# A change to a kernel

A Trainium2 kernel in raw Bass. Each change is traced through the code before it is run; then its result is given, and at the end why.

## The inputs

From the reference program:

~~~python
kernel_name = 'mk_adaln_attn_ffn_d2_seqx_r8_344e35'
~~~

The reference program's inputs, by name, type and shape:

~~~text
x: float32 [8, 128, 128]
cond_1024: float32 [8, 128]
L0_cond_router_W: float32 [256, 8]
L0_cond_router_bias: float32 [8]
L0_cond_w1: float32 [128, 256]
L0_cond_w3: float32 [128, 256]
L0_cond_w2: float32 [256, 128]
L0_cond_W1e: float32 [8, 128, 128]
L0_cond_W2e: float32 [8, 128, 128]
L0_attn_Win_f: float32 [512, 128]
L0_attn_convw_f: float32 [256, 4]
L0_attn_convb_f: float32 [256]
L0_attn_Wx_f: float32 [72, 256]
L0_attn_Wdt_f: float32 [256, 8]
L0_attn_bdt_f: float32 [256]
L0_attn_Alog_f: float32 [256, 32]
L0_attn_Dp_f: float32 [256]
L0_attn_Wout_f: float32 [128, 256]
L0_attn_ln_g_f: float32 [128]
L0_attn_ln_b_f: float32 [128]
L0_attn_Win_b: float32 [512, 128]
L0_attn_convw_b: float32 [256, 4]
L0_attn_convb_b: float32 [256]
L0_attn_Wx_b: float32 [72, 256]
L0_attn_Wdt_b: float32 [256, 8]
L0_attn_bdt_b: float32 [256]
L0_attn_Alog_b: float32 [256, 32]
L0_attn_Dp_b: float32 [256]
L0_attn_Wout_b: float32 [128, 256]
L0_attn_ln_g_b: float32 [128]
L0_attn_ln_b_b: float32 [128]
L0_attn_Wfuse: float32 [128, 256]
L0_attn_bfuse: float32 [128]
L0_cond2_Wx: float32 [128, 128]
L0_cond2_Wh: float32 [128, 128]
L0_cond2_b: float32 [128]
L0_ffn_weight: float32 [128, 128]
L1_cond_Wx: float32 [128, 512]
L1_cond_Wh: float32 [128, 512]
L1_cond_b: float32 [512]
L1_attn_Wr: float32 [128, 128]
L1_attn_Wk: float32 [128, 128]
L1_attn_Wv: float32 [128, 128]
L1_attn_Wo: float32 [128, 128]
L1_attn_decay: float32 [128]
L1_attn_ln_w: float32 [128]
L1_cond2_W1: float32 [128, 128]
L1_cond2_b1: float32 [128]
L1_cond2_W2: float32 [128, 128]
L1_cond2_b2: float32 [128]
L1_ffn_Wr: float32 [128, 8]
L1_ffn_router_bias: float32 [8]
L1_ffn_Wg: float32 [4, 128, 64]
L1_ffn_Wu: float32 [4, 128, 64]
L1_ffn_Wd: float32 [4, 64, 128]
L1_ffn_conv_w: float32 [4, 1, 128]
L1_ffn_conv_b: float32 [128]
~~~

## The kernel

This version passes the check below. Parts that the changes do not touch are left out, as marked.

~~~python
from contextlib import ExitStack
import concourse.bass as bass
from concourse import mybir
F32 = mybir.dt.float32
BF16 = mybir.dt.bfloat16
F16 = mybir.dt.float16
U32 = mybir.dt.uint32
ALU = mybir.AluOpType
ACT = mybir.ActivationFunctionType
AX_X = mybir.AxisListType.X
B, T, D = 8, 128, 128
N = B * T
HALF = N // 2
HB = B // 2
DI, NS, DC, DR = 256, 32, 4, 8
HS, E = 256, 8
G4 = 4
CH = 8
NCH = T // CH
CHB = CH * B
PT = 16
PW, PIECES = PT * B, T // PT
BD = 2 * NS + DR
SLOTS = 32
LIFT = 2.0 ** 14
PASSES, ALL = 4, 4 * NS
LN2 = 0.6931471805599453
FAR = 1.0e24
def columns(parts):
    at, place = 0, {}
    for name, width in parts:
        place[name] = (at, at + width)
        at += width
    return place, at
MAMBA = [("WinuT", DI), ("WinzT", DI), ("taps", DC * DI), ("WxBD", 2 * BD), ("WxC", 2 * 3 * NS), ("WdtP", DI),
         ("WoutT", 2 * D), ("Alog", 2 * NS), ("convb", 2), ("bdt", 2), ("Dp", 2), ("ln_g", 1), ("ln_b", 1)]
PACK0, W0 = columns([("xT", N), ("condT", B), ("RWx", E), ("RWt", E), ("rbias", E), ("decay", 1),
                     ("w1", HS), ("w3", HS), ("w2", HS), ("W1e", E * 128), ("W2e", E * 128)])
# ... lines 39 to 43 left out
CONF, WF = columns([("iota8", E), ("ident", 128), ("mean", 128), ("iotat", T), ("gate_lift", 1)])
CONB, WB = columns([("identb", 128), ("pick8", E * 128), ("less_mid", 3 * NS), ("less_lo", 3 * NS), ("pick46", 128),
                    ("gate_rows", G4 * CHB), ("pickpair", 256), ("pick32", NS * 128)])
def build(nc, pack0, pack1, conf, conb, rows, out):
    ctx = ExitStack()
    with ctx:
        scopes = [ctx]
        def sb(name, shape, dt=F32):
            return scopes[-1].enter_context(nc.sbuf_tensor(name, shape, dt))
        def sem(name):
            return ctx.enter_context(nc.semaphore(name))
        p0 = sb("p0", [128, W0])
        p1 = sb("p1", [128, W1])
        cf = sb("cf", [128, WF])
        cb = sb("cb", [128, WB], BF16)
        PS = ctx.enter_context(nc.psum_tensor("PS", [128, 8, 512], F32))
        def w(name):
            for src, place in ((p0, PACK0), (p1, PACK1), (cf, CONF), (cb, CONB)):
                if name in place:
                    a, b = place[name]
                    return src[:, a:b]
            raise KeyError(name)
        xT = w("xT")
        condT = w("condT")
        ident = w("ident")
        meanw = w("mean")
        pick32 = w("pick32")
        PADT = DC - 1 + T
# ... lines 72 to 85 left out
        wrest = sb("wrest", [128, 4 * D])
# ... lines 87 to 96 left out
        class Router:
            def __init__(self, name):
# ... lines 99 to 117 left out
                self.gates = sem(name + "_gates")
            def act(self, eng, bank):
                eng.wait_ge(self.logits, 1)
                eng.activation(self.s[:, :, :], PS[:, bank, 0:8 * E].rearrange("p (t e) -> p t e", e=E),
                               ACT.Sigmoid).then_inc(self.scored, 1)
            def dve(self, eng, bias, bank, multiply, consts):
                done = [0]
                def after(ins):
                    done[0] += 1
                    ins.then_inc(self.step, 1)
                    eng.wait_ge(self.step, done[0])
# ... lines 129 to 164 left out
                multiply(2)
                eng.wait_ge(self.turned, 1)
                eng.tensor_copy(self.gT[:, :], PS[0:3 * E, bank, :].bitcast(BF16)).then_inc(self.gates, 1)
            def pe_turn(self, eng, bank):
                n = 1 + 8 + 8 + 7 + 5 + 1 + 4
                eng.wait_ge(self.step, n)
                turned = PS[0:3 * E, bank, :].bitcast(BF16)
                for t in range(8):
                    mm = eng.transpose(turned[:, t * 128:(t + 1) * 128], self.parts[:, t, :], w("identb"))
                mm.then_inc(self.turned, 1)
        loads = ("tokens", "routing", "shared", "experts", "consts", "weights", "picks")
        loaded = {name: sem("loaded_" + name) for name in loads}
# ... lines 177 to 202 left out
        dt_ = sb("dt", [128, 2, 2, HALF])
        dtu = sb("dtu", [128, 2, 2, HALF])
# ... lines 205 to 207 left out
        dtr = sb("dtr", [BD, HALF])
# ... lines 209 to 216 left out
        YB, CB, XB, AB = (0, 1), 2, 3, (4, 6)
        rows_out = sem("rows_out")
        f_u, f_th, f_v, f_uc, f_zp, f_tz, f_z, f_bc, f_dtr, f_part, f_sub, f_dtp, f_spv, f_abs, f_e, f_ln, f_q, \
            f_dt, f_dtu, f_far = (sem("front_" + n) for n in (
                "u", "th", "v", "uc", "zp", "tz", "z", "bc", "dtr", "part", "sub", "dtp", "spv", "abs", "e", "ln", "q",
                "dt", "dtu", "far"))
        f_rest, f_max = sem("front_rest"), sem("front_max")
        k_yz, k_o, k_sq, k_cen, k_var, k_rstd, k_n, k_fuse, k_x1 = (
            sem("back_" + n) for n in ("yz", "o", "sq", "cen", "var", "rstd", "n", "fuse", "x1"))
        k_turn, k_back = sem("back_turned"), sem("back_by_channel")
        def seqs(ap):
            return ap.rearrange("p (b t) -> p b t", t=T)
        def col(name, d, i):
            a = PACK1[name + "_" + "fb"[d]][0] + i
            return p1[:, a:a + 1]
        def pos(eng, s, v):
            if v > 0:
                eng.wait_ge(s, v)
        def turn_bank(cf, m):
            if cf != 0:
                return PS[:, XB, :]
            return PS[:, 1 if 5 <= m < 9 or m in (13, 15) or m >= 19 else 0, :]
        def side_pe(eng, m, cb, cf):
            X = turn_bank(cf, m)
            if cf is not None:
                th, d = divmod(cf, 2)
                tag = "fb"[d]
                if m < 2 * DC + 1 and m != DC:
# ... lines 245 to 249 left out
                    elif m == 0:
                        eng.wait_ge(f_part, 3 * cf)
                        pos(eng, k_rstd, 2 * (cf - 2))
                        pos(eng, k_x1, (cf - 2) // 2)
                        eng.wait_ge(m_rev if d else m_in, th + 1)
                        eng.wait_ge(m_in, 2)
                    elif k == 0 and cf == 0:
# ... lines 257 to 275 left out
                elif m in (10, 11, 19, 20):
# ... lines 277 to 280 left out
                    elif m == 19:
                        eng.wait_ge(f_z, 2 * cf + (2 if cf else 1))
                    mm = eng.matmul(X[0:width, :], w(name + tag)[:, h * width:(h + 1) * width], uc[:, cf % 2, h, :],
                                    start=(h == 0), stop=(h == 1), skip_group_check=True)
                    if h:
                        mm.then_inc(f_bc, 1)
                elif m in (21, 22):
                    i = m - 21
                    eng.wait_ge(f_part, 3 * cf + i + 1)
                    eng.matmul(X[0:96, :], w(("less_mid", "less_lo")[i])[0:96, :], bc3[:, cf % 2, :],
                               start=False, stop=True, skip_group_check=True).then_inc(f_sub, 1)
                elif m in (13, 14):
                    h = m - 13
                    if h == 0 or cf == 0:
                        eng.wait_ge(f_dtr, cf + 1)
                    else:
                        eng.wait_ge(f_spv, 2 * cf + 1)
                    eng.matmul(X, w("WdtP_" + tag)[0:BD, h * 128:(h + 1) * 128], dtr[:, :], start=True,
                               stop=True).then_inc(f_dtp, 1)
            if cb is not None:
                if m in (23, 24):
                    h = m - 23
                    if h == 0:
                        eng.wait_ge(k_yz, 2 * cb + 2)
                        if cf is not None:
                            eng.wait_ge(f_part, 3 * cf + 3)
                        else:
                            eng.wait_ge(f_part, 12)
                            eng.wait_ge(k_rstd, 2 * cb)
                            eng.wait_ge(k_x1, cb // 2)
                    else:
# ... lines 312 to 321 left out
                    mm.then_inc(k_o, 1)
                elif m == 26:
                    eng.wait_ge(k_sq, cb + 1)
                    eng.wait_ge(k_cen, cb + 1)
                    eng.matmul(X, meanw, sq[:, :], start=True, stop=True).then_inc(k_var, 1)
                elif m == 30 and cb % 2 == 1:
                    eng.wait_ge(k_rstd, 2 * cb + 1)
                    for i in range(2):
                        eng.wait_ge(k_n, cb + i)
                        mm = eng.matmul(X, WfG[:, i, :], lnout[i][:, :], start=(i == 0), stop=(i == 1))
                    mm.then_inc(k_fuse, 1)
        def side_act(eng, m, cb, cf):
            X = turn_bank(cf, m)
            if cf is not None:
# ... lines 336 to 338 left out
                elif m in (3, 8):
                    h = (m - 3) // 5
                    eng.wait_ge(f_u, 2 * cf + h + 1)
                    pos(eng, f_z, 2 * cf - 1 + h)
                    eng.activation(th_[:, h, :], X, ACT.Tanh, scale=0.5, bias=cbh[:, d, h:h + 1]).then_inc(f_th, 1)
                    eng.wait_ge(f_th, 2 * cf + h + 1)
                    eng.activation(th_[:, h, :], th_[:, h, :], ACT.Identity, bias=eps[:, 2:3]).then_inc(f_v, 1)
                elif m in (15, 17):
                    h = (m - 15) // 2
                    eng.wait_ge(f_zp, 2 * cf + h + 1)
                    eng.wait_ge(f_uc, 2 * cf + h + 1)
                    eng.activation(th_[:, h, :], X, ACT.Tanh, scale=0.5).then_inc(f_tz, 1)
                    if cf == 0 and h:
                        eng.preload_act_table_set("natural_log_exp_and_others")
                elif m in (11, 20):
                    which = (m - 11) // 9
                    eng.wait_ge(f_bc, 2 * cf + which + 1)
                    if which == 0:
                        pos(eng, f_dtp, 2 * cf)
                        pos(eng, rows_out, 16 * cf)
                        eng.activation(dtr[:, :], X[0:BD, :], ACT.Copy).then_inc(f_dtr, 1)
                    else:
                        eng.activation(bc3[:, par, :], X[0:96, :], ACT.Copy).then_inc(f_part, 1)
                elif m in (21, 22):
                    eng.wait_ge(f_sub, 2 * cf + m - 20)
                    eng.activation(bc3[:, par, :], X[0:96, :], ACT.Copy).then_inc(f_part, 1)
                elif m in (13, 14):
                    h = m - 13
                    eng.wait_ge(f_dtp, 2 * cf + h + 1)
                    pos(eng, f_dt, cf)
                    eng.activation(spl[:, h, :], X, ACT.Abs, bias=col("bdt", d, h)).then_inc(f_abs, 1)
                    eng.activation(spv[:, h, :], X, ACT.Relu, bias=col("bdt", d, h)).then_inc(f_spv, 1)
                if m in (17, 18):
                    h = m - 17
                    eng.wait_ge(f_abs, 2 * cf + h + 1)
                    eng.activation(spe[:, h, :], spl[:, h, :], ACT.Exp, scale=-1.0).then_inc(f_e, 1)
            if cf != 0 and m == (24 if cf is None else 18):
                eng.preload_act_table_set("natural_log_exp_and_others")
            if cf is not None and m == 19:
                for h in range(2):
                    eng.wait_ge(f_e, 2 * cf + h + 1)
                    pos(eng, f_dt, cf)
                    eng.activation(spq[:, h, :], spe[:, h, :], ACT.Identity, bias=eps[:, 2:3]).then_inc(f_q, 1)
                for h in range(2):
                    eng.wait_ge(f_q, 4 * cf + h + 1)
# ... lines 384 to 389 left out
            if cb is not None:
                if m in (23, 24):
                    h = m - 23
                    eng.wait_ge(k_turn, 2 * cb + h + 1)
                    eng.activation(back[:, h, :], X, ACT.Copy).then_inc(k_back, 1)
                elif m == 25:
                    eng.wait_ge(k_o, cb + 1)
                    pos(eng, k_n, cb)
                    eng.activation(sq[:, :], X, ACT.Square).then_inc(k_sq, 1)
                    eng.activation(cen[:, :], X, ACT.Copy).then_inc(k_cen, 1)
                elif m == 26:
                    eng.wait_ge(k_var, cb + 1)
                    eng.activation(sd[:, :], X, ACT.Ln, bias=eps[:, 0:1]).then_inc(k_rstd, 1)
                elif m == 27:
                    eng.wait_ge(k_rstd, 2 * cb + 1)
                    eng.activation(sd[:, :], sd[:, :], ACT.Exp, scale=-0.5).then_inc(k_rstd, 1)
        def steps(eng, m, cf):
            par = cf % 2
# ... lines 408 to 414 left out
            elif m == 24:
                eng.wait_ge(f_max, cf + 1)
                eng.wait_ge(f_rest, cf + 1)
                eng.tensor_tensor(dt_[:, par, :, :], spl[:, :, :], spq[:, :, :], ALU.add).then_inc(f_dt, 1)
            elif m == 25:
                eng.wait_ge(f_dt, cf + 1)
                eng.tensor_tensor(dtu[:, par, :, :], uc[:, par, :, :], dt_[:, par, :, :], ALU.mult).then_inc(f_dtu, 1)
                eng.wait_ge(f_dtu, cf + 1)
                eng.memset(dt_[:, par, :, :].rearrange("p h (b t) -> p (h b) t", t=T)[:, :, 0:1], FAR)\
                   .then_inc(f_far, 1)
        def normalise(eng, m, cb):
            if m == 29:
                d = cb % 2
                eng.wait_ge(k_rstd, 2 * cb + 2)
                if cb >= 2:
                    eng.wait_ge(k_fuse, cb // 2)
                dst = seqs(lnout[d][:, :])
                eng.tensor_tensor(dst[:, :, ::-1] if d else dst, seqs(cen[:, :]), seqs(sd[:, :]), ALU.mult)\
                   .then_inc(k_n, 1)
        def side_pool(eng, m, cb, cf):
            if cf is not None:
                steps(eng, m, cf)
            if cb is not None:
                normalise(eng, m, cb)
# ... lines 439 to 465 left out
        PREP = 6
        POOL_FRONT = 2 * 8 + 2
        POOL_BACK = POOL_FRONT + 2 * 3
        PREP_ACTS = 11
        scopes.append(ExitStack())
        m_a, m_b, m_act, m_mul, m_acc, m_in, m_rev = (sem("moe_" + n)
                                                      for n in ("a", "b", "act", "mul", "acc", "in", "rev"))
# ... lines 473 to 479 left out
        SIDE_FROM = last[0] + 2
        PER_UNIT, EARLY = 3, 16
        def moe_side(side, eng, j):
            if j >= SIDE_FROM:
                lo = min((j - SIDE_FROM) * PER_UNIT, EARLY)
                for m in range(lo, min(lo + PER_UNIT, EARLY) if j < len(units) - 1 else SLOTS):
                    side(eng, m, None, 0)
        def load_inputs(eng):
            def load(dst, src, place, a, b, name):
                lo, hi = place[a][0], place[b][1]
                eng.dma_start(dst[:, lo:hi], src[:, lo:hi]).then_inc(loaded[name], 16)
# ... lines 491 to 499 left out
        def moe_pool(eng):
# ... lines 501 to 510 left out
            def did(ins):
                nonlocal n
                n += 1
                ins.then_inc(prep_pool, 1)
            def after(ins):
                did(ins)
                eng.wait_ge(prep_pool, n)
# ... lines 518 to 539 left out
            for th in range(2):
                if th:
                    L = 3 * D
                    did(eng.tensor_scalar(WxLs[:, 0:L], w("WxL")[:, 0:L], LIFT / 2, None, ALU.mult))
                    did(eng.tensor_scalar(WxLs[:, L:], w("WxL")[:, L:], LIFT, None, ALU.mult))
                    did(eng.tensor_scalar(WhLs[:, 0:L], w("WhL")[:, 0:L], 0.5, None, ALU.mult))
                    after(eng.tensor_copy(WhLs[:, L:], w("WhL")[:, L:]))
# ... lines 547 to 562 left out
                eng.tensor_copy(uin[1][:, th * HB:(th + 1) * HB, DC - 1:],
                                uin[0][:, th * HB:(th + 1) * HB, :DC - 2:-1]).then_inc(m_rev, 1)
        def moe_pe(eng):
            eng.wait_ge(pads, 1)
# ... lines 567 to 573 left out
            def accumulate(j):
                th, kind, i = units[j]
                wt = w("w2" if kind == "shared" else "W2e")[:, i * 128:(i + 1) * 128]
                eng.wait_ge(m_mul, j + 1)
                eng.matmul(PS[:, 6 + th, :], wt, mS[:, j % 2, :], start=(j == first[th]),
                           stop=(j == last[th]), skip_group_check=True).then_inc(m_acc, 1)
# ... lines 580 to 598 left out
            for j, (th, kind, i) in enumerate(units):
# ... lines 600 to 615 left out
                else:
                    eng.matmul(PS[:, 4 + j % 2, :], w("pick8")[0:3 * E, i * 128:(i + 1) * 128],
                               r0.gT[:, th * HALF:(th + 1) * HALF], start=True, stop=True).then_inc(m_b, 1)
                if j:
                    accumulate(j - 1)
# ... lines 621 to 624 left out
        def moe_act(eng):
            def prepare(j):
                if j == PREP:
# ... lines 628 to 631 left out
                    for d, tag in enumerate("fb"):
                        eng.activation(Aneg[:, d, :], w("Alog_" + tag), ACT.Exp).then_inc(prep_act, 1)
                    eng.wait_ge(prep_dve, 1)
                    eng.activation(ldec[:, :], sgd[:, :], ACT.Ln).then_inc(prep_act, 1)
# ... lines 636 to 645 left out
                elif j == PREP + 3:
                    eng.wait_ge(prep_pe, 2)
                    eng.activation(gate[:, :], PS[:, 1, 8:8 + B], ACT.Tanh, scale=0.25, bias=cb12[:, 1:2])\
                       .then_inc(prep_act, 1)
                    eng.activation(bF[:, :], PS[:, 1, 16:17], ACT.Identity, bias=w("bfuse")).then_inc(prep_act, 1)
                    eng.activation(qscale[:, :], PS[:, 1, 24:25], ACT.Copy, scale=1.0 / (D * D))\
                       .then_inc(prep_act, 1)
# ... lines 653 to 655 left out
            for j, (th, kind, i) in enumerate(units):
# ... lines 657 to 659 left out
                eng.activation(mG[:, j % 2, :], PS[:, 2 + j % 2, :],
                               ACT.Silu if kind == "shared" else ACT.Gelu).then_inc(m_act, 1)
                prepare(j)
                moe_side(side_act, eng, j)
        def moe_dve(eng):
            def multiply(j):
                eng.wait_ge(m_act, j + 1)
                eng.wait_ge(m_b, j + 1)
                if j >= 2:
                    eng.wait_ge(m_acc, j - 1)
                eng.tensor_tensor(mS[:, j % 2, :], mG[:, j % 2, :], PS[:, 4 + j % 2, :], ALU.mult)\
                   .then_inc(m_mul, 1)
            n = 0
            def did(ins):
                nonlocal n
                n += 1
                ins.then_inc(prep_dve, 1)
            def after(ins):
                did(ins)
                eng.wait_ge(prep_dve, n)
# ... lines 680 to 693 left out
            def prepare_gate():
                eng.wait_ge(prep_act, 8)
                eng.scalar_tensor_tensor(c2h[:, :], c2t[:, :], 1.0, c2v[:, :], ALU.add, ALU.mult)\
                   .then_inc(prep_c2h, 1)
            def prepare_rest():
                eng.wait_ge(prep_act, 11)
                did(eng.tensor_scalar(g1[:, :], gate[:, :], 0.5, 1.5, ALU.mult, ALU.add))
                after(eng.tensor_scalar(qscale[:, :], qscale[:, :], 1e-5, None, ALU.max))
                did(eng.tensor_scalar(qthr[:, 0:1], qscale[:, :], 0.5, None, ALU.mult))
                after(eng.tensor_scalar(qthr[:, 1:2], qscale[:, :], -0.5, None, ALU.mult))
                did(eng.tensor_scalar(wq[:, :], w("WqT"), qthr[:, 0:1], qscale[:, 0:1], ALU.is_gt, ALU.mult))
                after(eng.tensor_scalar(qneg[:, :], w("WqT"), qthr[:, 1:2], qscale[:, 0:1], ALU.is_lt, ALU.mult))
                did(eng.tensor_tensor(wq[:, :], wq[:, :], qneg[:, :], ALU.subtract))
            def done(th):
                eng.wait_ge(m_acc, last[th] + 1)
                eng.tensor_scalar(uin[0][:, th * HB:(th + 1) * HB, DC - 1:], seqs(PS[:, 6 + th, :]), 1.0 / 3.0,
                                  None, ALU.mult).then_inc(m_in, 1)
            eng.wait_ge(loaded["tokens"], 16)
            eng.tensor_tensor(cw[:, :, :], condT.unsqueeze(2).to_broadcast([128, B, E]),
                              w("RWt").unsqueeze(1).to_broadcast([128, B, E]), ALU.mult).then_inc(f_cond, 1)
            r0.dve(eng, w("rbias"), 1, multiply, loaded["consts"])
            for j in range(3, len(units)):
# ... lines 716 to 728 left out
        RING = 3
        spent = p0[:, PACK0["W1e"][0]:PACK0["W2e"][1]].rearrange("p (r h t) -> p r h t", h=2, t=HALF)
        midway = mid[:, :, :].rearrange("p (r h) t -> p r h t", h=2)
        more = sb("ring", [128, 2, 2, HALF])
        hCs = sb("hC", [128, RING, 2, HALF])
        back = sb("back", [128, 2, HALF])
        Brow = sb("Brow", [128, 4, HALF])
        Crow = sb("Crow", [128, 2, HALF])
        dBu = [midway[:, 0], midway[:, 1], more[:, 0]]
        hst = [spent[:, 0], spent[:, 1], more[:, 1]]
        hC = [hCs[:, i] for i in range(RING)]
        b_in = [sem(f"rows_b{i}") for i in range(4)]
        c_in = [sem(f"rows_c{i}") for i in range(2)]
        s_c, s_da, s_dbu, s_h, s_hv, s_hp, s_y = (sem("scan_" + n) for n in ("c", "dA", "dBu", "h", "hC", "hC_pool", "y"))
        lent = [g for g in range(ALL) if g % NS in (1, 4, 7, 9, 12, 15, 17, 24, 30)]
        kept = [g for g in range(ALL) if g not in lent]
        def products(g):
            return sum(k <= g for k in kept), sum(k <= g for k in lent)
        def flat(ap):
            return ap.rearrange("p h t -> p (h t)")
        def neighbours(c):
            return (c - 1 if c else None), (c + 1 if c + 1 < PASSES else None)
        def product_done(eng, g):
            if g >= 0:
                v, q = products(g)
                if g in lent:
                    eng.wait_ge(s_hp, q)
                else:
                    eng.wait_ge(s_hv, v)
        with nc.Block() as block:
            @block.sync
            def _(eng):
                load_inputs(eng)
                def put_rows(c):
                    eng.wait_ge(f_dtr, c + 1)
                    eng.dma_start(rows[c % 2, :, :], dtr[0:2 * NS, :]).then_inc(rows_out, 16)
                def fetch(g):
                    c, n = divmod(g, NS)
                    if n == 0:
                        eng.wait_ge(rows_out, 16 * (c + 1))
                    pos(eng, s_dbu, g - 3)
                    eng.dma_start(Brow[:, g % 4, :], rows[c % 2, n, :].partition_broadcast(128))\
                       .then_inc(b_in[g % 4], 16)
                    if g in lent:
                        j = lent.index(g)
                        pos(eng, s_hp, j - 1)
                        eng.dma_start(Crow[:, j % 2, :], rows[c % 2, NS + n, :].partition_broadcast(128))\
                           .then_inc(c_in[j % 2], 16)
                put_rows(0)
                for g in range(ALL):
                    fetch(g)
                    if g % NS == 16 and g // NS + 1 < PASSES:
                        put_rows(g // NS + 1)
            @block.tensor
            def _(eng):
                moe_pe(eng)
                def spread_c(g):
                    c, n = divmod(g, NS)
                    i = kept.index(g)
                    if n == 0:
                        eng.wait_ge(f_part, 3 * c + 3)
                    pos(eng, s_hv, i)
                    eng.matmul(PS[:, CB, :], pick32[0:96, n * 128:(n + 1) * 128], bc3[:, c % 2, :],
                               start=True, stop=True).then_inc(s_c, 1)
                def add_y(g):
                    c, n = divmod(g, NS)
                    if n == 0:
                        pos(eng, k_yz, 2 * c)
                        eng.wait_ge(f_z, 2 * c + 2)
                    product_done(eng, g)
                    for q in range(2):
                        for b in range(2):
                            for h in range(2):
                                at = b * DI + h * 128
                                mm = eng.matmul(PS[:, YB[q], at:at + 128],
                                                hC[g % RING][:, h, (2 * q + b) * 128:(2 * q + b + 1) * 128], ident,
                                                start=(n == 0 and at == 0), stop=(n == NS - 1), is_transpose=True,
                                                skip_group_check=True)
                        mm.then_inc(s_y, 1)
                def add_u(c, q):
                    for b in range(2):
                        for h in range(2):
                            at = b * DI + h * 128
                            eng.matmul(PS[:, YB[q], at:at + 128],
                                       uc[:, c % 2, h, (2 * q + b) * 128:(2 * q + b + 1) * 128], diagD[:, c % 2, h, :],
                                       start=False, stop=False, skip_group_check=True)
                eng.wait_ge(loaded["picks"], 16)
                for g in range(ALL):
                    c, m = divmod(g, NS)
                    if g - 1 in kept:
                        spread_c(g - 1)
                    if g >= 2:
                        add_y(g - 2)
                    if m in (26, 27):
                        add_u(c, m - 26)
                    side_pe(eng, m, *neighbours(c))
                if ALL - 1 in kept:
                    spread_c(ALL - 1)
# ... lines 827 to 831 left out
            def _(eng):
                moe_act(eng)
                def decay(g, h):
                    c, n = divmod(g, NS)
                    if n == 0:
                        eng.wait_ge(f_far, c + 1)
                    pos(eng, s_h, g - 1)
                    eng.activation(PS[:, AB[g % 2] + h, :], dt_[:, c % 2, h, :], ACT.Exp,
                                   scale=Aneg[:, c % 2, n + h * NS:n + h * NS + 1]).then_inc(s_da, 1)
                eng.wait_ge(prep_dve, 4)
                decay(0, 0)
                decay(0, 1)
                for g in range(ALL):
                    c, m = divmod(g, NS)
                    for h in range(2):
                        if g + 1 < ALL:
                            decay(g + 1, h)
                    side_act(eng, m, *neighbours(c))
                for m in range(SLOTS):
                    side_act(eng, m, PASSES - 1, None)
                eng.preload_act_table_set("exp_and_others")
            @block.gpsimd
            def _(eng):
                moe_pool(eng)
                def drive(g):
                    c, n = divmod(g, NS)
                    if n == 0:
                        eng.wait_ge(f_dtu, c + 1)
                    eng.wait_ge(b_in[g % 4], 16 * (g // 4 + 1))
                    pos(eng, s_h, g - 2)
                    eng.tensor_tensor(dBu[g % RING], dtu[:, c % 2, :, :],
                                      Brow[:, g % 4, :].unsqueeze(1).to_broadcast([128, 2, HALF]), ALU.mult)\
                       .then_inc(s_dbu, 1)
                def product(g):
                    j = lent.index(g)
                    eng.wait_ge(s_h, g + 1)
                    eng.wait_ge(c_in[j % 2], 16 * (j // 2 + 1))
                    pos(eng, s_y, 2 * (g - 2))
                    eng.tensor_tensor(hC[g % RING], hst[g % RING],
                                      Crow[:, j % 2, :].unsqueeze(1).to_broadcast([128, 2, HALF]), ALU.mult)\
                       .then_inc(s_hp, 1)
                drive(0)
                drive(1)
                for g in range(ALL):
                    c, m = divmod(g, NS)
                    if g + 2 < ALL:
                        drive(g + 2)
                    if g in lent:
                        product(g)
                    side_pool(eng, m, *neighbours(c))
            @block.vector
            def _(eng):
                moe_dve(eng)
                def product(g):
                    i = kept.index(g)
                    eng.wait_ge(s_h, g + 1)
                    eng.wait_ge(s_c, i + 1)
                    pos(eng, s_y, 2 * (g - 2))
                    eng.tensor_tensor(hC[g % RING], hst[g % RING],
                                      PS[:, CB, :].unsqueeze(1).to_broadcast([128, 2, HALF]), ALU.mult)\
                       .then_inc(s_hv, 1)
                def scan(g):
                    eng.wait_ge(s_da, 2 * g + 2)
                    eng.wait_ge(s_dbu, g + 1)
                    product_done(eng, g - RING)
                    a = PS[:, AB[g % 2]:AB[g % 2] + 2, :]
                    eng.tensor_tensor_scan(flat(hst[g % RING]), flat(a), flat(dBu[g % RING]), 0.0, ALU.mult, ALU.add)\
                       .then_inc(s_h, 1)
                def gated(c):
                    eng.wait_ge(s_y, (c + 1) * 2 * NS)
                    for h in range(2):
                        eng.tensor_tensor(yz[:, h, :], sz[:, c % 2, h, :], PS[:, YB[h], :], ALU.mult)\
                           .then_inc(k_yz, 1)
                for g in range(ALL):
# ... lines 906 to 930 left out
        RB, LB, FB = (0, 1), (2, 3), 4
        BR = 64 + G4
        LAG = 2
        l_cp = sem("lstm_cell_psum")
        def cell(c):
            return PS[:, LB[c % 2], G4 * CHB:G4 * CHB + B]
        TAIL, AFTER = 33, 33
        PAD = (DC - 1) * B
# ... lines 939 to 941 left out
        def pair(name, shape, dt=F32):
            return [sb(f"{name}{i}", shape, dt) for i in range(2)]
        rr, kk, kv, kvs, cum, st, yy, sq2, rb, at, cva, cvb, m46, m7 = (
            pair("tail_" + n, [128, PW]) for n in (
                "r", "k", "kv", "kvs", "cum", "state", "y", "sq", "rstd", "attn", "conv", "tap", "pass", "relu"))
# ... lines 947 to 963 left out
        NEWTON, ROUTE = 11, 13
        def tail_at(part, eng, t):
            for p in range(PIECES):
                k = t - PT * (p + 1)
                if 0 <= k < TAIL:
                    part(eng, p, k)
        def bt(ap):
            return ap.rearrange("p (b t) -> p b t", t=PT)
        def tb(ap):
            return ap.rearrange("p (t b) -> p b t", b=B)
        def tail_pe(eng, p, k):
            i, S = p % 2, slice(p * PW, (p + 1) * PW)
            V = slice(PAD + p * PW, PAD + (p + 1) * PW)
# ... lines 977 to 1026 left out
        def tail_act(eng, p, k):
            i = p % 2
            if k == 0:
                eng.wait_ge(t_kv, 3 * p + 1)
                eng.activation(rr[i][:, :], AB5[:, 0:PW], ACT.Tanh, scale=0.5 / LIFT).then_inc(t_r, 1)
            elif k == 1:
                eng.wait_ge(t_kv, 3 * p + 2)
                eng.activation(kk[i][:, :], AB5[:, PW:2 * PW], ACT.Copy, scale=1.0 / (LIFT * LIFT)).then_inc(t_k, 1)
            elif k == 8:
                eng.wait_ge(t_yy, p + 1)
# ... lines 1037 to 1041 left out
            elif k == 14:
                eng.wait_ge(t_o, p + 1)
                eng.activation(rb[i][:, :], AB5[:, PW:2 * PW], ACT.Copy).then_inc(t_rb, 1)
            elif k == 17:
                eng.wait_ge(t_lg, p + 1)
                eng.activation(tl[i][:, :], AB4[:, 136:136 + E], ACT.Tanh, scale=0.5).then_inc(t_tl, 1)
            elif k == 22:
                eng.wait_ge(t_gu, p + 1)
                eng.activation(tg[i][:, :], AB7[:, 0:2 * PW], ACT.Tanh, scale=0.5).then_inc(t_tg, 1)
            elif k == 25:
                eng.wait_ge(t_tr, p + 1)
                eng.activation(gT2[i][:, :], PS[0:3 * E, 4, 192:256].bitcast(BF16), ACT.Copy).then_inc(t_gT, 1)
        def tail_dve(eng, p, k):
            tail_dve_slot(eng, p, k)
            if p == PIECES - 1:
                tail_chain(eng, p, k)
        def tail_dve_slot(eng, p, k):
            i = p % 2
            V = slice(PAD + p * PW, PAD + (p + 1) * PW)
            def newton(n, ins):
                ins.then_inc(t_n, 1)
                eng.wait_ge(t_n, NEWTON * p + n)
            def route(n, ins):
                ins.then_inc(t_rt, 1)
                eng.wait_ge(t_rt, ROUTE * p + n)
# ... lines 1067 to 1094 left out
            elif k == 14:
                eng.wait_ge(t_rb, p + 1)
                eng.tensor_tensor(at[i][:, :], rb[i][:, :], AB5[:, 0:PW], ALU.mult).then_inc(t_at, 1)
            elif k == 17:
                eng.wait_ge(t_tl, p + 1)
# ... lines 1100 to 1144 left out
        def tail_chain(eng, p, k):
            i, S = p % 2, slice(p * PW, (p + 1) * PW)
            V = slice(PAD + p * PW, PAD + (p + 1) * PW)
# ... lines 1148 to 1179 left out
                def did(ins):
                    nonlocal n
                    n += 1
                    ins.then_inc(t_cv, 1)
                    eng.wait_ge(t_cv, n)
                def tap(dst, q, second):
                    src, by = vp[:, p * PW + q * B:(p + 1) * PW + q * B], p1[:, a0 + q:a0 + q + 1]
                    if second is None:
                        return eng.tensor_scalar(dst[i][:, :], src, by, None, ALU.mult)
                    return eng.tensor_scalar(dst[i][:, :], src, by, second, ALU.mult, ALU.add)
# ... lines 1190 to 1199 left out
                def preload_rnn(c):
                    if c >= 2:
                        eng.wait_ge(r_h, (c - 1) * CH)
                    eng.matmul(PS[:, RB[c % 2], 0:CHB], w("WxR"), x1[:, c * CHB:(c + 1) * CHB], start=True,
                               stop=False, skip_group_check=True)
                def rnn_step(t):
                    c, s = divmod(t, CH)
                    if t:
                        eng.wait_ge(r_h, t)
                    eng.matmul(PS[:, RB[c % 2], s * B:(s + 1) * B], w("WhR"),
                               hr[:, (t - 1) * B:t * B] if t else condT, start=False, stop=True,
                               skip_group_check=True).then_inc(r_mm, 1)
                def ternary(c):
                    eng.wait_ge(r_h, (c + 1) * CH)
                    if c:
                        eng.wait_ge(r_x2, c)
                    eng.matmul(PS[:, FB, 0:CHB], wq[:, :], hr[:, c * CHB:(c + 1) * CHB], start=True, stop=True)\
                       .then_inc(r_ffn, 1)
                def gates(c):
                    return PS[:, LB[c % 2], 0:G4 * CHB]
                def preload_bias(c):
                    eng.wait_ge(r_x2, c + 1)
                    if c >= 2:
                        eng.wait_ge(l_g, (c - 1) * CH)
                    eng.matmul(gates(c), bL3[0:BR, :], w("gate_rows")[0:BR, :], start=True, stop=False,
                               skip_group_check=True)
                def preload_gate(c, g):
                    eng.matmul(gates(c).rearrange("p (s g b) -> p s g b", g=G4, b=B)[:, :, g, :],
                               WxLs[:, g * 128:(g + 1) * 128],
                               x2[:, c * CHB:(c + 1) * CHB].rearrange("p (s b) -> p s b", b=B), start=False,
                               stop=False, skip_group_check=True)
                def lstm_step(t):
                    c, s = divmod(t, CH)
                    def into(g):
                        return gates(c)[:, (s * G4 + g) * B:(s * G4 + g + 1) * B]
# ... lines 1235 to 1329 left out
            def _(eng):
                for t in range(T + AFTER):
                    tail_at(tail_pool, eng, t)
            @block.sync
            def _(eng):
                for p in range(PIECES):
                    eng.wait_ge(t_res, p + 1)
                    eng.dma_start(out[:, p * PW:(p + 1) * PW], res[:, p * PW:(p + 1) * PW]).then_inc(stored, 16)
                eng.wait_ge(stored, 16 * PIECES)
def kernel(**inputs):
# ... lines 1340 to 1344 left out
    def packed(place, width, parts):
        a = np.zeros((128, width), np.float32)
        for name, v in parts.items():
            lo, hi = place[name]
            v = np.asarray(v)
            v = v.reshape(v.shape[0], -1)
            a[:v.shape[0], lo:lo + v.shape[1]] = v
        return a
    def blocks(m, rows=128):
        return m.reshape(-1, rows, m.shape[1]).transpose(1, 0, 2)
    def spaced(m):
        a = np.zeros((96, m.shape[1]), np.float32)
        for i in range(0, 96, 32):
            a[i:i + G4] = m
        return a
    def row128(v):
        return np.broadcast_to(v[None, :], (128, v.shape[0]))
# ... lines 1362 to 1415 left out
    args = [nc.dram_tensor(k, v.shape, mybir.dt.from_np(v.dtype), kind="ExternalInput").ap() for k, v in arrays.items()]
    out = nc.dram_tensor("y", (128, N), F32, kind="ExternalOutput").ap()
    rows = nc.dram_tensor("rows_bc", (2, 2 * NS, HALF), F32).ap()
# ... lines 1419 to 1423 left out
~~~

## The check

Each version is built for the chip and then run in the instruction-level simulator with its race detector on. The run must end, and the outputs must be finite and agree with the reference within bounds. A version can fail by a data race, a semaphore race, a deadlock, NaN or inf, wrong values, a read of memory that it has not written, or a refusal by the build. The simulator fills memory that was never written with NaN and refuses most reads of bytes that still belong to an earlier tile.

## Change 1, to the kernel above

~~~diff
--- before.py
+++ after.py
@@ -221,6 +221,7 @@
                 "u", "th", "v", "uc", "zp", "tz", "z", "bc", "dtr", "part", "sub", "dtp", "spv", "abs", "e", "ln", "q",
                 "dt", "dtu", "far"))
         f_rest, f_max = sem("front_rest"), sem("front_max")
+        f_bt, f_bT, f_dt_t, f_dT = (sem("front_" + n) for n in ("b_turned", "b_tokens", "dtu_turned", "dtu_tokens"))
         k_yz, k_o, k_sq, k_cen, k_var, k_rstd, k_n, k_fuse, k_x1 = (
             sem("back_" + n) for n in ("yz", "o", "sq", "cen", "var", "rstd", "n", "fuse", "x1"))
         k_turn, k_back = sem("back_turned"), sem("back_by_channel")
@@ -289,9 +290,30 @@
                     eng.wait_ge(f_part, 3 * cf + i + 1)
                     eng.matmul(X[0:96, :], w(("less_mid", "less_lo")[i])[0:96, :], bc3[:, cf % 2, :],
                                start=False, stop=True, skip_group_check=True).then_inc(f_sub, 1)
+                elif m == 12:
+                    eng.wait_ge(f_dtr, cf + 1)
+                    for b in range(HB):
+                        mm = eng.transpose(X[:, b * NS:(b + 1) * NS], dtr[0:NS, b * 128:(b + 1) * 128],
+                                           ident[0:NS, 0:NS])
+                    mm.then_inc(f_bt, 1)
+                elif m in (27, 28):
+                    q = m - 27
+                    if q == 0:
+                        eng.wait_ge(f_dtu, cf + 1)
+                        pos(eng, k_rstd, 2 * cf - 1)
+                    else:
+                        eng.wait_ge(f_dT, 2 * cf + 1)
+                    for b in range(2):
+                        for h in range(2):
+                            at = b * DI + h * 128
+                            mm = eng.transpose(X[:, at:at + 128],
+                                               dtu[:, cf % 2, h, (2 * q + b) * 128:(2 * q + b + 1) * 128], ident)
+                    mm.then_inc(f_dt_t, 1)
                 elif m in (13, 14):
                     h = m - 13
-                    if h == 0 or cf == 0:
+                    if h == 0:
+                        eng.wait_ge(f_bT, cf + 1)
+                    if cf == 0:
                         eng.wait_ge(f_dtr, cf + 1)
                     else:
                         eng.wait_ge(f_spv, 2 * cf + 1)
@@ -325,6 +347,8 @@
                     eng.wait_ge(k_cen, cb + 1)
                     eng.matmul(X, meanw, sq[:, :], start=True, stop=True).then_inc(k_var, 1)
                 elif m == 30 and cb % 2 == 1:
+                    if cf is not None:
+                        eng.wait_ge(f_dT, 2 * cf + 2)
                     eng.wait_ge(k_rstd, 2 * cb + 1)
                     for i in range(2):
                         eng.wait_ge(k_n, cb + i)
@@ -362,6 +386,15 @@
                 elif m in (21, 22):
                     eng.wait_ge(f_sub, 2 * cf + m - 20)
                     eng.activation(bc3[:, par, :], X[0:96, :], ACT.Copy).then_inc(f_part, 1)
+                elif m == 12:
+                    eng.wait_ge(f_bt, cf + 1)
+                    eng.activation(BT[:, par, :, :], X[:, 0:HB * NS].rearrange("p (b n) -> p b n", n=NS), ACT.Copy)\
+                       .then_inc(f_bT, 1)
+                elif m in (27, 28):
+                    q = m - 27
+                    eng.wait_ge(f_dt_t, 2 * cf + q + 1)
+                    eng.activation(dtuT[:, 2 * q:2 * q + 2, :], X.rearrange("p (b i) -> p b i", i=DI), ACT.Copy)\
+                       .then_inc(f_dT, 1)
                 elif m in (13, 14):
                     h = m - 13
                     eng.wait_ge(f_dtp, 2 * cf + h + 1)
@@ -732,18 +765,32 @@
         more = sb("ring", [128, 2, 2, HALF])
         hCs = sb("hC", [128, RING, 2, HALF])
         back = sb("back", [128, 2, HALF])
-        Brow = sb("Brow", [128, 4, HALF])
-        Crow = sb("Crow", [128, 2, HALF])
+        BROWS, CROWS = 2, 3
+        Brow = sb("Brow", [128, BROWS, HALF])
+        Crow = sb("Crow", [128, CROWS, HALF])
+        dtuT = sb("dtuT", [128, HB, DI])
+        BT = w("WinuT_f").rearrange("p (c b n) -> p c b n", c=2, n=NS)
         dBu = [midway[:, 0], midway[:, 1], more[:, 0]]
         hst = [spent[:, 0], spent[:, 1], more[:, 1]]
         hC = [hCs[:, i] for i in range(RING)]
-        b_in = [sem(f"rows_b{i}") for i in range(4)]
-        c_in = [sem(f"rows_c{i}") for i in range(2)]
+        b_in = [sem(f"rows_b{i}") for i in range(BROWS)]
+        c_in = [sem(f"rows_c{i}") for i in range(CROWS)]
         s_c, s_da, s_dbu, s_h, s_hv, s_hp, s_y = (sem("scan_" + n) for n in ("c", "dA", "dBu", "h", "hC", "hC_pool", "y"))
-        lent = [g for g in range(ALL) if g % NS in (1, 4, 7, 9, 12, 15, 17, 24, 30)]
+        lent = [g for g in range(ALL) if g % NS in (0, 2, 4, 5, 6, 8, 10, 12, 13, 14, 16, 18, 20, 21, 24, 28, 30)]
         kept = [g for g in range(ALL) if g not in lent]
+        turned = [g for g in range(6, ALL) if g % 2 == 0]
+        driven = [g for g in range(ALL) if g not in turned]
+        stage = [w(name).rearrange("p (b i) -> p b i", i=DI) for name in ("WxL", "WhL")]
+        stage += [wrest[:, :].rearrange("p (b i) -> p b i", i=DI),
+                  p0[:, PACK0["w1"][0]:PACK0["w3"][1]].rearrange("p (b i) -> p b i", i=DI)]
+        s_st, s_tu = sem("scan_staged"), sem("scan_turned")
         def products(g):
             return sum(k <= g for k in kept), sum(k <= g for k in lent)
+        def drive_done(eng, g):
+            if g in turned:
+                eng.wait_ge(s_tu, turned.index(g) + 1)
+            else:
+                eng.wait_ge(s_dbu, driven.index(g) + 1)
         def flat(ap):
             return ap.rearrange("p h t -> p (h t)")
         def neighbours(c):
@@ -766,14 +813,16 @@
                     c, n = divmod(g, NS)
                     if n == 0:
                         eng.wait_ge(rows_out, 16 * (c + 1))
-                    pos(eng, s_dbu, g - 3)
-                    eng.dma_start(Brow[:, g % 4, :], rows[c % 2, n, :].partition_broadcast(128))\
-                       .then_inc(b_in[g % 4], 16)
+                    if g in driven:
+                        i = driven.index(g)
+                        pos(eng, s_dbu, i - BROWS + 1)
+                        eng.dma_start(Brow[:, i % BROWS, :], rows[c % 2, n, :].partition_broadcast(128))\
+                           .then_inc(b_in[i % BROWS], 16)
                     if g in lent:
                         j = lent.index(g)
-                        pos(eng, s_hp, j - 1)
-                        eng.dma_start(Crow[:, j % 2, :], rows[c % 2, NS + n, :].partition_broadcast(128))\
-                           .then_inc(c_in[j % 2], 16)
+                        pos(eng, s_hp, j - CROWS + 1)
+                        eng.dma_start(Crow[:, j % CROWS, :], rows[c % 2, NS + n, :].partition_broadcast(128))\
+                           .then_inc(c_in[j % CROWS], 16)
                 put_rows(0)
                 for g in range(ALL):
                     fetch(g)
@@ -812,11 +861,22 @@
                             eng.matmul(PS[:, YB[q], at:at + 128],
                                        uc[:, c % 2, h, (2 * q + b) * 128:(2 * q + b + 1) * 128], diagD[:, c % 2, h, :],
                                        start=False, stop=False, skip_group_check=True)
+                def turn(g):
+                    j = turned.index(g)
+                    pos(eng, s_h, g - 1)
+                    for b in range(HB):
+                        eng.wait_ge(s_st, 2 * j + b // 2 + 1)
+                        for h in range(2):
+                            mm = eng.transpose(PS[:, AB[g % 2] + h, b * 128:(b + 1) * 128],
+                                               stage[(2 * j + b // 2) % 4][:, b % 2, h * 128:(h + 1) * 128], ident)
+                    mm.then_inc(s_tu, 1)
                 eng.wait_ge(loaded["picks"], 16)
                 for g in range(ALL):
                     c, m = divmod(g, NS)
                     if g - 1 in kept:
                         spread_c(g - 1)
+                    if g + 1 in turned:
+                        turn(g + 1)
                     if g >= 2:
                         add_y(g - 2)
                     if m in (26, 27):
@@ -835,9 +895,24 @@
                     c, n = divmod(g, NS)
                     if n == 0:
                         eng.wait_ge(f_far, c + 1)
-                    pos(eng, s_h, g - 1)
-                    eng.activation(PS[:, AB[g % 2] + h, :], dt_[:, c % 2, h, :], ACT.Exp,
+                    pos(eng, s_h, g - 2 if g in turned else g - 1)
+                    eng.activation(dBu[g % RING][:, h, :] if g in turned else PS[:, AB[g % 2] + h, :],
+                                   dt_[:, c % 2, h, :], ACT.Exp,
                                    scale=Aneg[:, c % 2, n + h * NS:n + h * NS + 1]).then_inc(s_da, 1)
+                def scale_b(g):
+                    c, n = divmod(g, NS)
+                    j = turned.index(g)
+                    if j == 0:
+                        eng.wait_ge(m_rev, 2)
+                    if n < 2:
+                        eng.wait_ge(f_dT, 2 * c + 2)
+                        eng.wait_ge(f_bT, c + 1)
+                    pos(eng, s_tu, j - 1)
+                    for b in range(HB):
+                        ac = eng.activation(stage[(2 * j + b // 2) % 4][:, b % 2, :], dtuT[:, b, :], ACT.Identity,
+                                            scale=BT[:, c % 2, b, n:n + 1])
+                        if b % 2:
+                            ac.then_inc(s_st, 1)
                 eng.wait_ge(prep_dve, 4)
                 decay(0, 0)
                 decay(0, 1)
@@ -846,6 +921,8 @@
                     for h in range(2):
                         if g + 1 < ALL:
                             decay(g + 1, h)
+                    if g + 3 in turned:
+                        scale_b(g + 3)
                     side_act(eng, m, *neighbours(c))
                 for m in range(SLOTS):
                     side_act(eng, m, PASSES - 1, None)
@@ -855,26 +932,27 @@
                 moe_pool(eng)
                 def drive(g):
                     c, n = divmod(g, NS)
-                    if n == 0:
+                    if n < 2:
                         eng.wait_ge(f_dtu, c + 1)
-                    eng.wait_ge(b_in[g % 4], 16 * (g // 4 + 1))
+                    i = driven.index(g)
+                    eng.wait_ge(b_in[i % BROWS], 16 * (i // BROWS + 1))
                     pos(eng, s_h, g - 2)
                     eng.tensor_tensor(dBu[g % RING], dtu[:, c % 2, :, :],
-                                      Brow[:, g % 4, :].unsqueeze(1).to_broadcast([128, 2, HALF]), ALU.mult)\
+                                      Brow[:, i % BROWS, :].unsqueeze(1).to_broadcast([128, 2, HALF]), ALU.mult)\
                        .then_inc(s_dbu, 1)
                 def product(g):
                     j = lent.index(g)
                     eng.wait_ge(s_h, g + 1)
-                    eng.wait_ge(c_in[j % 2], 16 * (j // 2 + 1))
+                    eng.wait_ge(c_in[j % CROWS], 16 * (j // CROWS + 1))
                     pos(eng, s_y, 2 * (g - 2))
                     eng.tensor_tensor(hC[g % RING], hst[g % RING],
-                                      Crow[:, j % 2, :].unsqueeze(1).to_broadcast([128, 2, HALF]), ALU.mult)\
+                                      Crow[:, j % CROWS, :].unsqueeze(1).to_broadcast([128, 2, HALF]), ALU.mult)\
                        .then_inc(s_hp, 1)
                 drive(0)
                 drive(1)
                 for g in range(ALL):
                     c, m = divmod(g, NS)
-                    if g + 2 < ALL:
+                    if g + 2 in driven:
                         drive(g + 2)
                     if g in lent:
                         product(g)
@@ -892,11 +970,11 @@
                        .then_inc(s_hv, 1)
                 def scan(g):
                     eng.wait_ge(s_da, 2 * g + 2)
-                    eng.wait_ge(s_dbu, g + 1)
+                    drive_done(eng, g)
                     product_done(eng, g - RING)
-                    a = PS[:, AB[g % 2]:AB[g % 2] + 2, :]
-                    eng.tensor_tensor_scan(flat(hst[g % RING]), flat(a), flat(dBu[g % RING]), 0.0, ALU.mult, ALU.add)\
-                       .then_inc(s_h, 1)
+                    bank = flat(PS[:, AB[g % 2]:AB[g % 2] + 2, :])
+                    a, b = (flat(dBu[g % RING]), bank) if g in turned else (bank, flat(dBu[g % RING]))
+                    eng.tensor_tensor_scan(flat(hst[g % RING]), a, b, 0.0, ALU.mult, ALU.add).then_inc(s_h, 1)
                 def gated(c):
                     eng.wait_ge(s_y, (c + 1) * 2 * NS)
                     for h in range(2):
~~~

### Trace

1. Hunks in diff order.
 - Four new semaphores: f_bt, f_bT, f_dt_t, f_dT.
 - side_pe m==12: four transposes of dtr[0:32] blocks into X[:, 0:128]. m 27, 28: four transposes each of dtu into X[:, 0:512].
 - side_pe m 13, 14: the wait condition is reshaped (f_bT, f_dtr, f_spv).
 - side_pe m==30: extra f_dT wait.
 - side_act m==12: X to BT. m 27, 28: X to dtuT.
 - Buffers: Brow 4 to 2 rows, Crow 2 to 3, dtuT new, BT laid over WinuT_f. Lists lent, turned, driven and stage are new or altered, with s_st and s_tu.
 - sync fetch: slots are indexed through driven and lent.
 - PE: turn(g) writes PS banks AB[g%2]+h from stage.
 - ACT: decay writes dBu for turned g; scale_b writes stage.
 - Pool: drive only for driven g. DVE: scan swaps a and b for turned g.

2. m==12 for cf=0. `turn_bank(0, 12)` gives bank 0. The previous user of bank 0 is the m=11 result, read by ACT into dtr with f_dtr. PE waits `f_dtr, cf + 1`, which covers both the dtr data and the read of the bank. ACT m==12 waits f_bt. The shapes agree: in [32,128], identity [32,32], out [128,32]. At m=13 PE waits f_bT, so m=14 on bank 0 comes after ACT's read.

3. m 13 and 14, wait by wait. The old code read `if h == 0 or cf == 0: wait f_dtr; else: wait f_spv 2*cf+1`. The new code reads `if h == 0: wait f_bT, cf+1`, then a separate `if cf == 0: wait f_dtr ... else: wait f_spv, 2*cf+1`.
 - cf=0, h=0: f_bT>=1, f_dtr>=1. Both are reachable.
 - cf=0, h=1: f_dtr>=1. Reachable.
 - cf=1, h=0: f_bT>=2, then f_spv>=3. The else branch is now taken for h=0 too, where formerly it was taken only for h=1.

4. Can f_spv reach 3 before the PE matmul of cf=1, m=13? The printed increment is in side_act m 13, 14: `eng.activation(spv[:, h, :], X, ACT.Relu, ...).then_inc(f_spv, 1)`, one per half. Pass 0 gives 2. The third comes from cf=1, m=13, preceded by `eng.wait_ge(f_dtp, 2 * cf + h + 1)`, that is f_dtp>=3. f_dtp is incremented by the m 13, 14 matmul: 2 from pass 0, and the third is the matmul standing behind the f_spv wait. So PE waits for f_spv=3, ACT waits for f_dtp=3, and each needs the other.

5. Could an omitted line raise f_spv? The unchanged h=1 wait, `f_spv >= 2*cf+1`, guards reuse of the single bank XB after the h=0 Relu has read it; two increments per pass is exactly the count that makes this guard work. An extra increment would spoil it. The printed pair matches that count, and f_abs waits `2*cf+h+1` have the same form. No printed line gives a third.

6. When is it reached? In the main loop g=0..31 has c=0, so neighbours(0) = (None, 1) and cf=1. PE meets it at g=13. PE then never issues turn(15 onward), spread_c or add_y for later g; ACT stops in side_act at m=13, and DVE's scan starves of s_da. The sync and Pool queues stop on s_hp and s_h. The run cannot end. This is independent of timing.

7. Is the code before g=13 sound enough to get there? turned starts at 6. scale_b(6) runs on ACT at g=3: stage slots 0 and 1 (WxL, WhL), m_rev>=2, `pos(s_tu, -1)` nothing. It increments s_st to 2. turn(6) on PE at g=5 waits s_h>=5, so scan 4, the last user of bank pair AB[0], is done; it waits s_st 1 and 2. decay(6) writes dBu[0] after s_h>=4, meaning scan 3, which used dBu[0], is done. scan(6) waits s_da>=14 and s_tu>=1. Its operands are one SBUF tensor and one PSUM tensor, so the one-PSUM-input rule of the Trainium skill's PSUM page holds.

8. Does row fetching stall earlier? driven is 0..5, 7, 9, and so on. Fetch of driven index 2 waits s_dbu>=1, from drive(0); drive(2) runs at Pool g=0 after drives 0 and 1. Crow index 3 (g=5) waits s_hp>=1, from product(0). Both are reachable, and b_in counts 16*(i//2+1) match one fetch per slot in turn.

9. cf=0, m 27 writes bank 1 after f_dtu>=1. Has ACT's m=22 read of bank 1 finished? No explicit f_part wait stands there when cb is None and cf is 0. The chain runs f_dtu, f_dt, `f_rest`; the increment of f_rest is left out, so whether it follows the m=22 copy in ACT's order cannot be read. This remains an unproved race, not a finding.

10. BT lies over WinuT_f, which is 256 columns = 2*4*32. BT[par=0] is written in cf=0 at m=12. If the u matmuls of cf=2 read WinuT_f directly, the values would be wrong; those lines are left out. That pass lies after the stall in any case.

11. dtuT reuse: scale_b(30) is issued on ACT at g=27 before side_act m=27 overwrites dtuT, and ScalarE's queue is strict FIFO, with a read preceding a write. scale_b(32) at g=29 waits f_dT>=4, incremented at m 27 and 28. PE m==30's wait f_dT>=2*cf+2 follows the same increments. No second cycle here.

12. Weighing: the possible race of step 9 rests on unseen lines, and step 10 comes later. The cycle of steps 3 to 6 is certain on every schedule at g=13 of the first scan pass. The forecast is a hang between TensorE on f_spv>=3 and ScalarE on f_dtp>=3.

Verdict before the run: it deadlocks (chance of passing: 3 in 100).

### Result

The version failed with a data race.

~~~text
PsumBankConflict: PSUM bank conflict (core 0): PE WRITE(PS) and the earlier Activation READ(PS) both use PSUM bank 1, partitions 0-31, and nothing orders them: the earlier instruction is Activation instruction #55 and engine PE is only synchronized with Activation instructions through #54.
Prior Instruction I-3011 : ACT Activation wait:S[front_sub]>=2 out=[dt.bfloat16@bc3_set:[[1024, 96], [1, 512]]] in=[dt.float32@PS_set+512:[[4096, 96], [1, 512]], 0, 1, 0] func=ActivationFunctionType.Copy  update:S[front_part]++1
Current Instruction I-535 :  PE Matmult wait:S[front_dtu]>=1 out=[dt.float32@PS_set+512:[[4096, 128], [1, 128]]] in=[dt.float32@cf_set+8:[[393, 128], [1, 128]], dt.float32@dtu_set:[[2048, 128], [1, 128]]] start_tensor_calc=True stop_tensor_calc=True is_transpose=True tile_size=(128, 128) tile_position=(0, 0) 
~~~

## Trying a fix

Step 9 left this race open. The PE write is `side_pe`'s m=27 transpose of cf=0, waiting `front_dtu` >= 1. Activation #55 is the m=22 copy of bank 1 into `bc3`, waiting `front_sub` >= 2, which raises `f_part` to 3. PE knows Activation only through #54, so the new branch lacks a wait for `f_part` >= 3*cf+3. Placed for every cf, it also serves `spread_c`, whose n=0 wait is lost because n=0 is now lent. Two hangs wait behind it: the h=0 wait for `f_spv` (steps 3 to 6), and `pos(eng, k_rstd, 2 * cf - 1)`. For cf=1 the latter asks for 1 before pass cb=0 has begun. With cb=cf-2, the m=26 Ln raises `k_rstd` to 2*cb+1 = 2*cf-3, the count needed.

~~~diff
--- before.py
+++ after.py
@@ -301,5 +301,6 @@
                     if q == 0:
                         eng.wait_ge(f_dtu, cf + 1)
-                        pos(eng, k_rstd, 2 * cf - 1)
+                        eng.wait_ge(f_part, 3 * cf + 3)
+                        pos(eng, k_rstd, 2 * cf - 3)
                     else:
                         eng.wait_ge(f_dT, 2 * cf + 1)
@@ -314,5 +315,5 @@
                     if h == 0:
                         eng.wait_ge(f_bT, cf + 1)
-                    if cf == 0:
+                    elif cf == 0:
                         eng.wait_ge(f_dtr, cf + 1)
                     else:
~~~

The `f_part` wait orders the bank 1 write after Activation #55, and ACT reaches that copy without needing PE's m=27. With `elif`, h=0 waits only for `f_bT`, and h=1 keeps `f_spv`. The `k_rstd` count is reached at m=26 of the same pass. The remaining risk is the reuse of `WinuT_f`, `wrest` and the other `stage` memory, whose readers are partly left out, and the main scan, which no run has reached yet. Chance of passing: 73 in 100.

The patched version failed with a data race.

~~~text
RaceCondition: Single-core race (core 0)
WRITE(dtuT) without proper synchronization with prior op READ(dtuT) which is Activation instruction #187, but this WRITE is only synchronized with Activation instructions through #182.
Prior Instruction I-3246 : ACT Activation wait:S[scan_turned]>=11 out=[dt.float32@p1_set+5554:[[8266, 128], [1, 256]]] in=[dt.float32@dtuT_set:[[1024, 128], [1, 256]], 0, dt.float32@p1_set+30:[[8266, 128], [1, 1]], 0] func=ActivationFunctionType.Identity 
Current Instruction I-3251 : ACT Activation wait:S[front_dtu_turned]>=3 out=[dt.float32@dtuT_set:[[1024, 128], [1, 512]]] in=[dt.float32@PS_set+1536:[[4096, 128], [1, 512]], 0, 1, 0] func=ActivationFunctionType.Copy  update:S[front_dtu_tokens]++1
~~~

### A second try, on top of the first

The bank 1 race is gone and the run now reaches g=27 of the first scan pass, so the first patch held but fell short: a race it hid now shows. Activation #187, waiting `scan_turned` >= 11, is `scale_b(30)` (j=12 waits j-1), reading `dtuT`. I-3251, waiting `front_dtu_turned` >= 3, is `side_act`'s m=27 of cf=1, overwriting `dtuT`. Both sit on ACT at g=27, and ACT is synchronized with its own instructions only through #182. Queue order, on which step 11 relied, does not satisfy the detector. The write must wait for the readers' own count: `s_st` rises by two per turned g, so 2*13 = 26 before cf=1, and 58 before cf=2. Counting `turned` below cf*NS gives 0 for cf=0. The wait at m=27 covers m=28 too.

~~~diff
--- before.py
+++ after.py
@@ -394,4 +394,5 @@
                 elif m in (27, 28):
                     q = m - 27
+                    pos(eng, s_st, 2 * sum(k < cf * NS for k in turned))
                     eng.wait_ge(f_dt_t, 2 * cf + q + 1)
                     eng.activation(dtuT[:, 2 * q:2 * q + 2, :], X.rearrange("p (b i) -> p b i", i=DI), ACT.Copy)\
~~~

`scale_b(30)` is issued before `side_act` at m=27, and its last increment brings `s_st` to exactly 26, so the wait is reachable and puts every read of the old `dtuT` before either write. Later increments come behind the wait on the same engine. `BT` needs no such wait: its halves alternate and the `s_h` waits lie between. The later passes and the tail remain unrun, with readers of `wrest` and `WinuT_f` partly left out, so a further fault is possible. Chance of passing: 77 in 100.

The patched version passed the check.

The run confirms the first conflict and the `dtuT` overwrite are ordered and that the patched waits complete; it was not run on a chip. It proves neither hang nor any hunk alone. The patch is a cure and keeps all that the change set out to do. The second run stopped at ScalarE's g=27, before the first scan pass had ended.

## Why change 1 failed

For the first fault, the deciding rule is that two engines on one PSUM bank and quadrant need an order between them. The Trainium skill's PSUM page agrees: TensorE writing while ScalarE reads there, if they overlap, raises `PSUM_COLLISION` and can give wrong data. A chip would be exposed too; that is not run. Before the change no m=27 write existed for cf=0. In later passes with a cb, m=23 already waits `f_part, 3 * cf + 3`.

The second fault has its own rule: the detector takes a ScalarE write over bytes that an earlier ScalarE instruction reads as ordered only behind an awaited completion of that read or an explicit drain. Issue order on ScalarE's queue does not count. Before the change `dtuT` did not exist. Whether a chip would let the later copy overtake the read is not shown by the run.

The trace in hindsight. Step 12 went wrong. Step 9 had the pair and bank, then left it as "an unproved race, not a finding". Step 12 put the g=13 cycle first without comparing times: `moe_side` passes cf=0 and runs to `SLOTS` on the last unit, so cf=0's m=27 comes before the scan loop. Step 9 could have noted that the m=22 copy makes the third `f_part` increment, and that the printed lines await only the values 1 and 2 by then.

The `f_spv` cycle of steps 3 to 6 holds by the code (its hang was not run); the patched version removes it through `elif cf == 0`.

Step 11's "No second cycle here" is false: `pos(eng, k_rstd, 2 * cf - 1)` is another hang at cf=1 (not run), removed by `2 * cf - 3`. Step 11 also closed `dtuT` reuse on strict FIFO, which is issue order; the detector did not accept that in the second run, and the patched version waits on `s_st` there.

To carry over. When a change adds a TensorE write to a shared PSUM bank, find the last access to the bank by another engine and a wait, direct or through a chain of other waits, that puts the completion of that access before the write, separately for the first pass where `pos` or a None neighbour drops waits. Do the same for a buffer that one engine both reads and overwrites: queue order is not an awaited completion. Rank faults by when each is met in the run.
